# Start-up path and DMA traffic of a raw-Bass attention and MoE layer: stack loads, FFN weight loads, the first q/k split and the final-norm slots

A Trainium2 kernel in raw Bass, reviewed for correctness before it was run.

## The reference

~~~python
import numpy as np
import jax
import jax.numpy as jnp
def _softmax(x, axis=-1):
    return jax.nn.softmax(x, axis=axis)
def _gelu(x):
    return jax.nn.gelu(x, approximate=True)
def _silu(x):
    return jax.nn.silu(x)
def _sigmoid(x):
    return jax.nn.sigmoid(x)
def _layernorm(x, axis=-1, eps=1e-05):
    m = jnp.mean(x, axis=axis, keepdims=True)
    v = jnp.var(x, axis=axis, keepdims=True)
    return (x - m) / jnp.sqrt(v + eps)
def _scatter_add(tgt, idx, src, axis=0):
    return tgt.at[idx].add(src)
def _segment_sum(src, seg, n):
    return jax.ops.segment_sum(src, seg, n)
kernel_name = 'mk_sandwich_d1_jaxref_r8_d1a82f'
def setup_inputs(seed: int=0):
    np.random.seed(seed)
    _w = jnp.asarray
    def _L0_attn_setup():
        import jax, jax.numpy as jnp
        import numpy as np
        D_MODEL = 128
        N_HEADS = 16
        HEAD_DIM = D_MODEL // N_HEADS
        SCALE = HEAD_DIM ** (-0.5)
        MIN_VAL = jnp.finfo(jnp.float32).min
        def _split_heads(y):
            B, T, _ = y.shape
            return y.reshape(B, T, N_HEADS, HEAD_DIM).transpose(0, 2, 1, 3)
        key = jax.random.key(seed)
        ks = jax.random.split(key, 7)
        B, T = (1, 256)
        s = D_MODEL ** (-0.5)
        return {'x': jax.random.normal(ks[0], (B, T, D_MODEL), dtype=jnp.float32), 'Wq': jax.random.normal(ks[1], (D_MODEL, D_MODEL), dtype=jnp.float32) * s, 'Wk1': jax.random.normal(ks[2], (D_MODEL, D_MODEL), dtype=jnp.float32) * s, 'Wk2': jax.random.normal(ks[3], (D_MODEL, D_MODEL), dtype=jnp.float32) * s, 'Wv': jax.random.normal(ks[4], (D_MODEL, D_MODEL), dtype=jnp.float32) * s, 'Wo': jax.random.normal(ks[5], (D_MODEL, D_MODEL), dtype=jnp.float32) * s, 'lambda_logit': jnp.zeros((N_HEADS,), dtype=jnp.float32)}
    _L0_attn_in = _L0_attn_setup()
    def _L0_ffn_setup():
        import jax, jax.numpy as jnp
        import numpy as np
        DIM = 128
        HIDDEN = 512
        E = 8
        K = 2
        def _ffn_hidden(h, multiple_of=32):
            h = int(2 * h / 3)
            return multiple_of * ((h + multiple_of - 1) // multiple_of)
        EXP_HID = _ffn_hidden(HIDDEN)
        SH_HID = _ffn_hidden(HIDDEN // 2)
        def _swiglu(t, a, b, c):
            return jax.nn.silu(t @ a) * (t @ c) @ b
        key = jax.random.key(seed)
        ks = jax.random.split(key, 8)
        def xavier(k, shape, fan_in, fan_out):
            lim = np.sqrt(6.0 / (fan_in + fan_out)).astype(np.float32)
            return jax.random.uniform(k, shape, jnp.float32, -lim, lim)
        return {'x': jax.random.normal(ks[0], (2, 256, DIM), jnp.float32), 'gate_w': xavier(ks[1], (E, DIM), DIM, E), 'w1': xavier(ks[2], (E, DIM, EXP_HID), DIM, EXP_HID), 'w2': xavier(ks[3], (E, EXP_HID, DIM), EXP_HID, DIM), 'w3': xavier(ks[4], (E, DIM, EXP_HID), DIM, EXP_HID), 'sw1': xavier(ks[5], (DIM, SH_HID), DIM, SH_HID), 'sw2': xavier(ks[6], (SH_HID, DIM), SH_HID, DIM), 'sw3': xavier(ks[7], (DIM, SH_HID), DIM, SH_HID)}
    _L0_ffn_in = _L0_ffn_setup()
    _d = {'L0_attn_x': _L0_attn_in['x'], 'L0_attn_Wq': _L0_attn_in['Wq'], 'L0_attn_Wk1': _L0_attn_in['Wk1'], 'L0_attn_Wk2': _L0_attn_in['Wk2'], 'L0_attn_Wv': _L0_attn_in['Wv'], 'L0_attn_Wo': _L0_attn_in['Wo'], 'L0_attn_lambda_logit': _L0_attn_in['lambda_logit'], 'L0_ffn_gate_w': _L0_ffn_in['gate_w'], 'L0_ffn_w1': _L0_ffn_in['w1'], 'L0_ffn_w2': _L0_ffn_in['w2'], 'L0_ffn_w3': _L0_ffn_in['w3'], 'L0_ffn_sw1': _L0_ffn_in['sw1'], 'L0_ffn_sw2': _L0_ffn_in['sw2'], 'L0_ffn_sw3': _L0_ffn_in['sw3']}
    _x0 = _d['L0_attn_x']
    _d['L0_attn_x'] = jax.random.normal(jax.random.fold_in(jax.random.key(seed), 1), (8, 512, 128), dtype=_x0.dtype)
    del _x0
    return _d
def reference(L0_attn_x, L0_attn_Wq, L0_attn_Wk1, L0_attn_Wk2, L0_attn_Wv, L0_attn_Wo, L0_attn_lambda_logit, L0_ffn_gate_w, L0_ffn_w1, L0_ffn_w2, L0_ffn_w3, L0_ffn_sw1, L0_ffn_sw2, L0_ffn_sw3):
    def _L0_attn_ref(x, Wq, Wk1, Wk2, Wv, Wo, lambda_logit):
        import jax, jax.numpy as jnp
        import numpy as np
        D_MODEL = 128
        N_HEADS = 16
        HEAD_DIM = D_MODEL // N_HEADS
        SCALE = HEAD_DIM ** (-0.5)
        MIN_VAL = jnp.finfo(jnp.float32).min
        def _split_heads(y):
            B, T, _ = y.shape
            return y.reshape(B, T, N_HEADS, HEAD_DIM).transpose(0, 2, 1, 3)
        B, T, _ = x.shape
        q = _split_heads(x @ Wq.T)
        k1 = _split_heads(x @ Wk1.T)
        k2 = _split_heads(x @ Wk2.T)
        v = _split_heads(x @ Wv.T)
        s1 = jnp.einsum('bhqd,bhkd->bhqk', q, k1) * SCALE
        s2 = jnp.einsum('bhqd,bhkd->bhqk', q, k2) * SCALE
        causal = jnp.arange(T)[None, :] <= jnp.arange(T)[:, None]
        s1 = jnp.where(causal[None, None], s1, MIN_VAL)
        s2 = jnp.where(causal[None, None], s2, MIN_VAL)
        attn_exp = jax.nn.softmax(s1, axis=-1)
        attn_noise = jax.nn.softmax(s2, axis=-1)
        lam = jax.nn.sigmoid(lambda_logit)[None, :, None, None]
        attn = attn_exp - lam * attn_noise
        denom = jnp.maximum(jnp.sum(jnp.abs(attn), axis=-1, keepdims=True), 1e-06)
        attn = attn / denom
        out = jnp.einsum('bhqk,bhkd->bhqd', attn, v)
        out = out.transpose(0, 2, 1, 3).reshape(B, T, D_MODEL)
        return out @ Wo.T
    def _L0_ffn_ref(x, gate_w, w1, w2, w3, sw1, sw2, sw3):
        import jax, jax.numpy as jnp
        import numpy as np
        DIM = 128
        HIDDEN = 512
        E = 8
        K = 2
        def _ffn_hidden(h, multiple_of=32):
            h = int(2 * h / 3)
            return multiple_of * ((h + multiple_of - 1) // multiple_of)
        EXP_HID = _ffn_hidden(HIDDEN)
        SH_HID = _ffn_hidden(HIDDEN // 2)
        def _swiglu(t, a, b, c):
            return jax.nn.silu(t @ a) * (t @ c) @ b
        B, S, D = x.shape
        xt = x.reshape(-1, D)
        T = xt.shape[0]
        logits = xt @ gate_w.T
        scores = jax.nn.softmax(logits, axis=-1)
        topk_w, topk_i = jax.lax.top_k(scores, K)
        comb = jnp.zeros((T, E), x.dtype).at[jnp.arange(T)[:, None], topk_i].add(topk_w)
        y = jnp.zeros_like(xt)
        for e in range(E):
            y = y + comb[:, e:e + 1] * _swiglu(xt, w1[e], w2[e], w3[e])
        y = y.reshape(B, S, D)
        return y + _swiglu(x, sw1, sw2, sw3)
    x = L0_attn_x
    x = x + _layernorm(_L0_attn_ref(_layernorm(x, axis=-1), L0_attn_Wq, L0_attn_Wk1, L0_attn_Wk2, L0_attn_Wv, L0_attn_Wo, L0_attn_lambda_logit), axis=-1)
    x = x + _layernorm(_L0_ffn_ref(_layernorm(x, axis=-1), L0_ffn_gate_w, L0_ffn_w1, L0_ffn_w2, L0_ffn_w3, L0_ffn_sw1, L0_ffn_sw2, L0_ffn_sw3), axis=-1)
    return x
_drawn_inputs = setup_inputs
def setup_inputs(seed=0):
    import zlib
    import numpy as np
    out = dict(_drawn_inputs(seed))
    spreads = {'L0_attn_lambda_logit': (0.0, 0.1)}
    factors = {}
    for name, (base, spread) in spreads.items():
        noise = np.random.default_rng([zlib.crc32(name.encode()), seed]).standard_normal(out[name].shape)
        drawn = base * np.exp(spread * noise) if base else spread * noise
        out[name] = jnp.asarray(drawn.astype(out[name].dtype))
    for name, factor in factors.items():
        out[name] = (out[name] * factor).astype(out[name].dtype)
    return out
~~~

## The kernel before

This version passed the check below.

Parts that the change does not touch are left out, as marked.

~~~python
import concourse.bass as bass
from concourse import mybir
from contextlib import ExitStack
def diff_attention_moe_layer(nc, x, Wq, Wk1, Wk2, Wv, Wo, lam, gate_w, w1, w2, w3, sw1, sw2, sw3, out):
    fp32, bf16 = mybir.dt.float32, mybir.dt.bfloat16
    ALU, ACT, AX = mybir.AluOpType, mybir.ActivationFunctionType, mybir.AxisListType
    B, T, D = x.shape
    P = 128
    H = lam.shape[0]
    HD = D // H
    NJ = T // P
    G = 4
    NG = H // G
    STEPS = NJ * NG
    SLOTS = STEPS * G
    E, _, HID = w1.shape
    SH = sw1.shape[1]
    SCALE = float(HD) ** -0.5
    EPS = 1e-5
    PARTS = 3
    KR = PARTS * PARTS * HD
    RING = 3
    groups = [[P, SH - P]] + [[P, P, HID - 2 * P] for _ in range(E)]
    chunks = [(e, c, rows) for e, ch in enumerate(groups) for c, rows in enumerate(ch)]
    NC, NI, HT = len(chunks), 2 * len(chunks), T // 2
    items = [(e, c, rows, half) for e, c, rows in chunks for half in range(2)]
    NE = len(groups)
    first_item = [min(k for k in range(NI) if items[k][0] == e) for e in range(NE)]
    last_item = [max(k for k in range(NI) if items[k][0] == e) for e in range(NE)]
    T1, T2, WO, T4, LOGITS = (2, 1), (2, 2), (2, 3), (0, 0), (0, 1)
    TAIL_FILLS = (T1, T2, WO, T4, LOGITS)
    def plan(rate):
        item_at, down_at, k, credit, waiting = {}, {}, 0, 1.0, []
        for s in range(FIRST_SLOT, SLOTS):
            n, i = s // G, s % G
            credit = min(credit + rate * (BASE + n // NG + 1), 3.0)
            if waiting and waiting[0][1] + DOWN_LAG <= s and (n % NG, i) not in TAIL_FILLS:
                down_at[s] = waiting.pop(0)[0]
                continue
            item_at[s] = []
            while k < NI and credit >= 1.0 and len(item_at[s]) < 2:
                if waiting and waiting[0][0] <= items[k][0] - 2:
                    break
                item_at[s].append(k)
                credit -= 1.0
                if k in last_item:
                    waiting.append((items[k][0], s))
                k += 1
        return item_at, down_at, k == NI and not waiting
    FIRST_SLOT, DOWN_LAG, BASE, LAST_DOWN = 17, 3, 1.0, 59
    rate = 0.05
    while not plan(rate)[2] or max(plan(rate)[1]) > LAST_DOWN:
        rate += 0.005
    item_at, down_at, _ = plan(rate)
    slot_of = {k: s for s, ks in item_at.items() for k in ks}
    down_slot = {e: s for s, e in down_at.items()}
    gate_at = {s + 1: ks for s, ks in item_at.items()}
    comb_at = {s + 1: e for s, e in down_at.items()}
    assert all(slot_of[first_item[e + 2]] > down_slot[e] for e in range(NE - 2))
    FINAL_STATS, FINAL_APPLY = 61, 63
    V_SLOT = 8
    N1_SLOT, QK_SLOTS, SPLIT_SLOTS = 9, (10, 12, 14), (15, 20, 25)
    STATS_SLOT, APPLY_SLOT = 4, 7
    scratch = nc.dram_tensor("qk_parts", (3, PARTS, HD, H, T), bf16).ap()
    ctx = ExitStack()
    with ctx:
        def sb(name, shape, dt=fp32):
            return ctx.enter_context(nc.sbuf_tensor(name, shape, dt))
        def bank(name):
            return ctx.enter_context(nc.psum_tensor(name, [P, 512], fp32))
        def sem(name):
            return ctx.enter_context(nc.semaphore(name))
        GR = 6
        stacks = [sb(n, [KR, H, T], bf16) for n in ("q_stack", "k1_stack", "k2_stack")]
        ex = sb("ex", [P, 2, 2, G, T])
        xb = sb("xb", [P, G, T])
        xT = sb("xT", [P, G, T])
        vpad = sb("vpad", [P, NJ, H, 32])
        w1s, w3s = sb("w1s", [P, NC, P]), sb("w3s", [P, NC, P])
        w2s = sb("w2s", [P, NC, P])
        gact = sb("gact", [P, 2, 3, T])
        th, prod = sb("th", [P, GR, HT]), sb("prod", [P, GR, HT])
# ... lines 83 to 85 left out
        xin, n1T, xres = sb("xin", [P, NJ, D]), sb("n1T", [P, T]), sb("xres", [P, NJ, D])
        qf = sb("qf", [P, 3, T])
        parts = sb("parts", [P, PARTS, T], bf16)
        osb = sb("osb", [P, NG, P])
        on = sb("on", [P, H, HD])
        ao, n2, onT = (osb[:, i, :] for i in range(3))
        wT = sb("wT", [P, 5, P])
# ... lines 93 to 98 left out
        Z = sb("Z", [P, 2, 2, G])
# ... lines 100 to 110 left out
        cgt, keep = sb("cgt", [P, NJ]), sb("keep", [P, NJ, E])
        fence_cell, xres_cell, pool_cell = (sb(f"{n}_cell", [P, 1]) for n in ("fence", "xres", "pool"))
        x_cell = sb("x_cell", [P, G])
        wload = xT[:, 0:2, :].rearrange("p a b -> p (a b)")
        S = [bank(f"S{i}") for i in range(RING)]
        TB, OB, HA, HB, YB = bank("TB"), bank("OB"), bank("HA"), bank("HB"), bank("YB")
        names = """
        ld_w ld_ffn ld_x ld_xres ld_lam pool_consts lam_exp
        s_full s_free nm_ready last_exps x_ready t_full t_evac
        proj_full proj_evac o_full o_evac  y_full h_full h1c_ready acc_done n2t_ready n2_ready
        st_in st_att st_x1 st_out rs_in rs_att rs_x1 rs_out n1_ready xin_free xres_free
        parts_ready parts_stored parts_free stack_in_use stack_free logits_ready gexp_ready
        out_ready out_stored dve_chain pool_chain pe_setup
        qf_mono p_mono y_mono g_mono""".split()
        q = {n: sem(n) for n in names}
        stack_loaded = [sem(f"stack_loaded{g}") for g in range(NG)]
        q.update({f"stack_loaded{g}": s for g, s in enumerate(stack_loaded)})
        class Tally:
            def __init__(self, eng, rings=()):
                self.eng, self.n = eng, {}
# ... lines 131 to 147 left out
        Y_BODY = NE + 5 * NJ
        def y_base(b):
            return 0 if isinstance(b, int) and b == 0 else b * Y_BODY - (NE + 5 + 2)
        block = ctx.enter_context(nc.Block())
        def bodies(eng, f):
# ... lines 153 to 157 left out
        def fills(n):
            return [[0, 1]] if n // NG <= 1 else [[0], [1]]
        def x_buffer(m, attn):
            return xb if attn or m < STEPS - 1 else ex[:, m % 2, 0, :, :]
        H_RING = {True: 2, False: 4}
        def h_regions(k, attn):
            bank = ([HA, HB] if attn else [HA, HB, S[0], S[1]])[k % H_RING[attn]]
            return bank[:, 0:HT], bank[:, HT:T]
        def tail_block(n, i, attn, prev):
            back = 2 if n % NG == 0 else 1
            return (n // NG - back) % NJ, attn if n // NG >= back else prev
        FILLS = sum(G * len(fills(n)) for n in range(STEPS))
        assert FILLS % RING == 0
        first_fill = [sum(G * len(fills(m)) for m in range(n)) for n in range(STEPS)]
        @block.sync
        def _(sp):
            t = Tally(sp)
            def store_parts_and_stack(wait_free):
                for m in range(3):
                    t.wait("parts_ready")
                    for i in range(PARTS):
                        sp.dma_start(scratch[m, i].rearrange("d h t -> h d t"),
                                     parts[:, i, :]).then_inc(q["parts_stored"], 16)
                    t.wait("parts_stored", 16 * PARTS)
                    sp.sem_inc(q["parts_free"], 1)
                for g in range(NG):
                    if wait_free:
                        t.wait("stack_free")
                    hs = slice(G * g, G * (g + 1))
                    for i in range(PARTS):
                        for jj in range(PARTS):
                            r = (PARTS * i + jj) * HD
                            sp.dma_start(stacks[0][r:r + HD, hs, :],
                                         scratch[0, i, :, hs, :]).then_inc(stack_loaded[g], 16)
                        r = PARTS * i * HD
                        for m in (1, 2):
                            sp.dma_start(stacks[m][r:r + PARTS * HD, hs, :],
                                         scratch[m, :, :, hs, :].rearrange("i d h t -> (i d) h t")
                                         ).then_inc(stack_loaded[g], 16)
            def load_rows(dst, b):
                return sp.dma_start(dst[:, :, :], x[b].rearrange("(j p) d -> p j d", p=P)
                                    if isinstance(b, int) else
                                    x[bass.ds(b, 1)].rearrange("a (j p) d -> (a p) j d", p=P))
            load_rows(xin, 0).then_inc(q["ld_x"], 16)
            for i, w in enumerate((Wq, Wk1, Wk2, Wv, Wo)):
                sp.dma_start(wload[:, i * P:(i + 1) * P], w).then_inc(q["ld_w"], 16)
            sp.dma_start(wload[0:E, 5 * P:6 * P], gate_w).then_inc(q["ld_w"], 16)
            load_rows(xres, 0).then_inc(q["ld_xres"], 16)
            store_parts_and_stack(False)
            def body(b, attn, prev, nxt):
                if nxt:
                    t.wait("xin_free")
                    load_rows(xin, b + 1).then_inc(q["ld_x"], 16)
                if prev and attn:
                    t.wait("xres_free")
                    load_rows(xres, b).then_inc(q["ld_xres"], 16)
                if nxt:
                    t.wait("stack_in_use")
                    store_parts_and_stack(True)
                if prev:
                    t.wait("out_ready")
                    o = out[b - 1].rearrange("(j p) d -> p j d", p=P) if isinstance(b, int) else \
                        out[bass.ds(b - 1, 1)].rearrange("a (j p) d -> (a p) j d", p=P)
                    sp.dma_start(o, yacc[:, :, :]).then_inc(q["out_stored"], 16)
                t.rebase()
            t.rebase()
            bodies(sp, body)
        @block.gpsimd
        def _(pool):
            t = Tally(pool, [("parts_free", 1)])
            gp = nc.gpsimd
            pool.sem_inc(q["out_stored"], 16)
            def chain(ins):
                ins.then_inc(q["pool_chain"], 1)
                t.wait("pool_chain")
            def wait_mono(name, value):
                pool.wait_ge(q[name], value)
                pool.sem_inc(q["pool_chain"], 1)
                t.wait("pool_chain")
            def inv_sqrt(kind, cols, done):
                t.wait("st_" + kind)
                chain(gp.tensor_scalar(ve[kind][:, cols], mv[kind][:, cols, 1], EPS, 0.0, ALU.add, ALU.add))
                n = cols.stop - cols.start
                gp.tensor_tensor(rstd[kind][:, cols], ve[kind][:, cols], half[:, 0:n], ALU.pow).then_inc(done, 1)
            gp.memset(half[:], -0.5)
            gp.memset(ident[:], 0.0)
            chain(gp.memset(maskf[:], 0.0))
            gp.affine_select(out=ident[:, :], in_=ident[:, :], compare_op=ALU.not_equal, fill=1.0, base=0,
                             pattern=[[-1, P]], channel_multiplier=1)
            gp.affine_select(out=maskf[:, :], in_=maskf[:, :], compare_op=ALU.is_ge, fill=-3.0e38, base=0,
                             pattern=[[-1, P]], channel_multiplier=1).then_inc(q["pool_consts"], 1)
            gp.memset(w1s[:], 0.0)
            chain(gp.memset(w3s[:], 0.0))
            for src, sh, dst in ((w1, sw1, w1s), (w3, sw3, w3s)):
                flat = dst[:, 2:, :].rearrange("p (e c) n -> p e (c n)", e=E)
                pool.dma_start(flat[:, :, 0:HID], src.rearrange("e d h -> d e h")).then_inc(q["ld_ffn"], 16)
                pool.dma_start(dst[:, 0:2, :].rearrange("p c n -> p (c n)")[:, 0:SH], sh).then_inc(q["ld_ffn"], 16)
            w2e = w2s[:, 2:, :].rearrange("p (e c) n -> p e c n", e=E)
            for e, ch in enumerate(groups):
                src = sw2 if e == 0 else w2[e - 1]
                for c, rows in enumerate(ch):
                    dst = w2s[0:rows, c, :] if e == 0 else w2e[0:rows, e - 1, c, :]
                    pool.dma_start(dst, src[c * P:c * P + rows, :]).then_inc(q["ld_ffn"], 16)
            inv_sqrt("in", slice(0, NJ), q["rs_in"])
            def split(b, m):
                t.wait("parts_free")
                wait_mono("qf_mono", 3 * b + (m + 1))
                chain(gp.tensor_scalar(parts[:, 0, :], qf[:, m, :], 1.0, 0.0, ALU.mult, ALU.add))
                chain(gp.tensor_tensor(qf[:, m, :], qf[:, m, :], parts[:, 0, :], ALU.subtract))
                chain(gp.tensor_scalar(parts[:, 1, :], qf[:, m, :], 1.0, 0.0, ALU.mult, ALU.add))
                gp.tensor_tensor(parts[:, 2, :], qf[:, m, :], parts[:, 1, :],
                                 ALU.subtract).then_inc(q["parts_ready"], 1)
            for m in range(3):
                split(0, m)
            t.rebase()
            def body(b, attn, prev, nxt):
                y, pb = y_base(b), p_base(b)
                for s in range(SLOTS):
                    n, i = s // G, s % G
                    _, tail = tail_block(n, i, attn, prev)
                    if tail and n % NG == 2 and i == 3:
                        inv_sqrt("att", slice(0, 1), q["rs_att"])
                    if tail and n % NG == 3 and i == 2:
                        inv_sqrt("x1", slice(0, 1), q["rs_x1"])
                    for k in gate_at.get(s, ()) if prev else ():
                        e, c, _, half = items[k]
                        pool.wait_ge(q["p_mono"], pb + (k + 1))
                        chain(gp.tensor_tensor(th[:, k % GR, :], th[:, k % GR, :], prod[:, k % GR, :], ALU.mult))
                        gp.tensor_tensor(gact[:, e % 2, c, half * HT:(half + 1) * HT], th[:, k % GR, :],
                                         prod[:, k % GR, :], ALU.add).then_inc(q["g_mono"], 1)
                    if prev and s in comb_at:
                        e = comb_at[s]
                        wait_mono("y_mono", y + (y_index(attn, prev, e) + 1))
                        if e == 0:
                            t.wait("out_stored", 16)
                            gp.tensor_scalar(yacc[:, :, :], yexp[:, 0, :, :], 1.0, 0.0, ALU.mult,
                                             ALU.add).then_inc(q["acc_done"], 1)
                        else:
                            chain(gp.memset(pool_cell[:, :], 0.0))
                            gp.tensor_tensor(yacc[:, :, :], yacc[:, :, :], yexp[:, e % 2, :, :],
                                             ALU.add).then_inc(q["acc_done"], 1)
                    if nxt and s == STATS_SLOT:
                        inv_sqrt("in", slice(0, NJ), q["rs_in"])
                    if nxt and s in SPLIT_SLOTS:
                        m = SPLIT_SLOTS.index(s)
                        split(b + 1, m)
                    if prev and s == FINAL_STATS:
                        inv_sqrt("out", slice(0, NJ), q["rs_out"])
                t.rebase()
            def y_index(attn, prev, e):
# ... lines 308 to 312 left out
                return count
            bodies(pool, body)
            pool.wait_ge(q["out_stored"], 16)
        @block.scalar
        def _(act):
            t = Tally(act)
            act.dma_start(nlam[:, :], lam.partition_broadcast(P)).then_inc(q["ld_lam"], 16)
            act.wait_ge(q["ld_lam"], 16)
# ... lines 321 to 323 left out
            nc.scalar.copy(maskb[:, :], maskf[:, :]).then_inc(q["pe_setup"], 1)
            def evac(dst, src):
                t.wait("t_full")
                return nc.scalar.copy(dst, src)
            evac(wT[:, 0:4, :].rearrange("p a b -> p (a b)"), TB[:, :]).then_inc(q["t_evac"], 1)
            t.wait("t_full")
            nc.scalar.copy(wT[:, 4, :], TB[:, 0:P])
            nc.scalar.copy(gT[:, :], TB[:, P:P + E]).then_inc(q["t_evac"], 1)
            def evac_proj(dst, src, done, scale=1.0):
                t.wait("proj_full")
                if scale == 1.0:
                    nc.scalar.copy(dst, src).then_inc(q[done], 1)
                else:
                    nc.scalar.mul(dst, src, scale).then_inc(q[done], 1)
            def evac_n1():
                evac_proj(n1T[:, :], HB[:, :], "proj_evac")
            def evac_qk(m):
                evac_proj(qf[:, m, :], (HA, HB)[m % 2][:, :], "qf_mono", SCALE if m == 0 else 1.0)
            evac_n1()
            for m in range(3):
                evac_qk(m)
            t.rebase()
            def exps(n, i, last):
                par, N = n % 2, P * (n // NG + 1)
                f = first_fill[n] + i * len(fills(n))
                for mats in fills(n):
                    t.wait("nm_ready")
                    for c, m in enumerate(mats):
                        ins = nc.scalar.activation(ex[:, par, m, i, 0:N], S[f % RING][:, c * N:(c + 1) * N],
                                                   ACT.Exp, bias=nm[:, par, i, m:m + 1], scale=1.0,
                                                   accum_out=Z[:, par, m, i:i + 1])
                    ins.then_inc(q["last_exps"] if last and f >= FILLS - RING else q["s_free"], 1)
                    f += 1
            def evac_x(n, i):
                N = P * (n // NG + 1)
                evac(xT[:, i, 0:N], TB[:, 0:N]).then_inc(q["t_evac"], 1)
            def body(b, attn, prev, nxt):
                gb = p_base(b)
                for s in range(SLOTS):
                    n, i = s // G, s % G
                    if attn:
                        exps(n, i, not nxt)
                    haveC = attn if n >= 2 else prev
                    if haveC:
                        evac_x((n - 2) % STEPS, i)
# ... lines 369 to 371 left out
                    if attn and s == V_SLOT:
                        evac_proj(vpad[:, :, :, 0:HD].rearrange("p a b c -> p (a b) c"),
                                  HA[:, :].rearrange("p (a c) -> p a c", c=HD), "proj_evac")
                    if nxt and s == N1_SLOT:
                        evac_n1()
                    if nxt and s in QK_SLOTS:
                        evac_qk(QK_SLOTS.index(s))
                    for k in item_at.get(s, ()) if prev else ():
                        if k >= GR:
                            act.wait_ge(q["g_mono"], gb + (k - GR + 1))
# ... lines 382 to 393 left out
        def _(dve):
            t = Tally(dve)
            v = nc.vector
            def chain(ins):
                ins.then_inc(q["dve_chain"], 1)
                t.wait("dve_chain")
# ... lines 400 to 402 left out
            def after(mark):
                dve.wait_ge(q["dve_chain"], mark)
            def stats(kind, src, cols):
                for c, a in zip(cols, src):
                    m = note(v.bn_stats(bst[kind][:, c, :], a))
                after(m)
                for c in cols:
                    ins = v.bn_aggr(mv[kind][:, c, :], bst[kind][:, c, :])
                ins.then_inc(q["st_" + kind], 1)
            def normalise(dst, src, kind, c):
                return v.tensor_scalar(dst, src, mv[kind][:, c, 0:1], rstd[kind][:, c:c + 1],
                                       ALU.subtract, ALU.mult)
            v.memset(vpad[:], 0.0)
            chain(v.memset(keep[:], 1.0))
            chain(v.memset(keep[:, :, 0:1], 0.0))
            def fence():
                chain(v.memset(fence_cell[:, :], 0.0))
            def ln_in_stats():
                t.wait("ld_x", 16)
                stats("in", [xin[:, j, :] for j in range(NJ)], range(NJ))
            def ln_in_apply():
                t.wait("rs_in")
                for j in range(NJ):
                    ins = normalise(xin[:, j, :], xin[:, j, :], "in", j)
                ins.then_inc(q["n1_ready"], 1)
            ln_in_stats()
            ln_in_apply()
            dve.wait_ge(q["lam_exp"], 1)
            chain(v.tensor_scalar(nlam[:, :], nlam[:, :], 1.0, None, ALU.add))
            chain(v.reciprocal(nlam[:, :], nlam[:, :]))
            chain(v.tensor_scalar(nlam[:, :], nlam[:, :], -1.0, None, ALU.mult))
            t.rebase()
            def row_max(n, i):
                par, N = n % 2, P * (n // NG + 1)
                f = first_fill[n] + i * len(fills(n))
                for mats in fills(n):
                    t.wait("s_full")
                    v.tensor_reduce(nm[:, par, i, mats[0]:mats[-1] + 1],
                                    S[f % RING][:, 0:len(mats) * N].rearrange("p (m n) -> p m n", n=N),
                                    AX.X, ALU.max, negate=True).then_inc(q["nm_ready"], 1)
                    f += 1
            def coefs(m):
                par, g = m % 2, m % NG
                note(v.reciprocal(rz[:, :], Z[:, par, 1, :]))
                note(v.tensor_tensor(cz[:, :], nlam[:, G * g:G * g + G], Z[:, par, 0, :], ALU.mult))
                mark = note(v.tensor_scalar(zg[:, par, :], Z[:, par, 0, :], 1e-6, None, ALU.mult))
                after(mark)
                mark = note(v.tensor_tensor(nc_[:, :], cz[:, :], rz[:, :], ALU.mult))
                after(mark)
            def abs_sum(m, h, src):
                after(t.n["dve_chain"])
                note(v.tensor_reduce(sab[:, m % 2, h:h + 1], src[:, h, 0:P * (m // NG + 1)], AX.X, ALU.add,
                                     apply_absolute_value=True))
            def denominators(m):
                g = m % NG
                after(t.n["dve_chain"])
                note(v.tensor_tensor(den[:, G * g:G * g + G], sab[:, m % 2, :], zg[:, m % 2, :], ALU.max))
            def combine(m, h, dst):
                par, N = m % 2, P * (m // NG + 1)
                v.scalar_tensor_tensor(out=dst[:, h, 0:N], in0=ex[:, par, 1, h, 0:N],
                                       scalar=nc_[:, h:h + 1], in1=ex[:, par, 0, h, 0:N],
                                       op0=ALU.mult, op1=ALU.add).then_inc(q["x_ready"], 1)
            def tail_slot(n, i, jt):
# ... lines 466 to 468 left out
                if (n % NG, i) == T1:
                    after(t.n["dve_chain"])
                    t.wait("y_full")
                    v.tensor_tensor(on[:, :, :], YB[:, :].rearrange("p (h d) -> p h d", d=32)[:, :, 0:HD],
                                    rden[:, :].unsqueeze(2).broadcast_to([P, H, HD]),
                                    ALU.mult).then_inc(q["y_mono"], 1)
                if (n % NG, i) == T2:
# ... lines 476 to 482 left out
                if n % NG == 3 and i == 1:
                    t.wait("rs_att")
                    chain(normalise(ao[:, :], ao[:, :], "att", 0))
                    if jt == 0:
                        t.wait("ld_xres", 16)
                    chain(v.tensor_tensor(x1_new[:, jt, :], ao[:, :], xres[:, jt, :], ALU.add))
                    stats("x1", [x1_new[:, jt, :]], [0])
                if n % NG == 3 and i == 3:
# ... lines 491 to 504 left out
            def router_exp():
                fence()
                chain(v.tensor_reduce(lmx[:, :], lg[:, :, :], AX.X, ALU.max))
                v.tensor_tensor(lg[:, :, :], lg[:, :, :], lmx[:, :].unsqueeze(2).broadcast_to([P, NJ, E]),
                                ALU.subtract).then_inc(q["logits_ready"], 1)
            def router_top2():
                t.wait("gexp_ready")
                chain(v.tensor_reduce(se[:, :], sc[:, :, :], AX.X, ALU.add))
                chain(v.reciprocal(se[:, :], se[:, :]))
                chain(v.tensor_tensor(sc[:, :, :], sc[:, :, :], se[:, :].unsqueeze(2).broadcast_to([P, NJ, E]), ALU.mult))
                for j in range(NJ):
                    m = note(v.max(m8[:, j, :], sc[:, j, :]))
                after(m)
                second = m8[:, :, 1:2].broadcast_to([P, NJ, E])
                v.tensor_tensor(gtv[:, :, :], sc[:, :, :], second, ALU.is_gt)
                v.tensor_tensor(cgt[:, :], m8[:, :, 0], m8[:, :, 1], ALU.is_gt)
# ... lines 521 to 533 left out
            def body(b, attn, prev, nxt):
                for s in range(SLOTS):
# ... lines 536 to 557 left out
                    if prev and s in comb_at:
                        e = comb_at[s]
                        t.wait("y_full")
                        if e >= 2:
                            dve.wait_ge(q["acc_done"], e - 1)
                        dst = yexp[:, e % 2, :, :]
                        src = YB[:, :].rearrange("p (j d) -> p j d", j=NJ)
                        if e == 0:
                            v.tensor_copy(dst, src).then_inc(q["y_mono"], 1)
                        else:
                            v.tensor_tensor(dst, src, comb[:, :, e - 1:e].broadcast_to([P, NJ, D]),
# ... lines 569 to 581 left out
                    if prev and s == FINAL_STATS:
                        dve.wait_ge(q["acc_done"], NE)
                        t.next("acc_done", NE)
                        stats("out", [yacc[:, j, :] for j in range(NJ)], range(NJ))
# ... lines 586 to 592 left out
                t.rebase()
            bodies(dve, body)
        @block.tensor
        def _(pe):
            t = Tally(pe, [("t_evac", 1), ("s_free", RING)])
            mm, tr = nc.tensor.matmul, nc.tensor.transpose
            def t_fill_wait():
                t.wait("t_evac")
            def t_fill_keep():
                pe.wait_ge(q["t_evac"], t.n["t_evac"] + 1)
            pe.wait_ge(q["ld_w"], 6 * 16)
            pe.wait_ge(q["pe_setup"], 1)
            t_fill_wait()
            for i in range(4):
# ... lines 607 to 616 left out
            def project(m, b):
                bank, half_t = (HA, HB)[m % 2], T // 2
                if m == 2:
                    pe.wait_ge(q["qf_mono"], 3 * b + 1)
                first = mm(bank[:, 0:half_t], wT[:, m, :], n1T[:, 0:half_t], start=True, stop=True)
                if m == 0:
# ... lines 623 to 630 left out
            def scores(n, i, signal=None):
                j, h = n // NG, G * (n % NG) + i
                N = P * (j + 1)
                f = first_fill[n] + i * len(fills(n))
                for mats in fills(n):
                    t.wait("s_free")
                    for c, m in enumerate(mats):
                        first = mm(S[f % RING][:, c * N:(c + 1) * N], stacks[0][:, h, j * P:(j + 1) * P],
                                   stacks[1 + m][:, h, 0:N], start=True, stop=False)
                        if signal:
                            first.then_inc(q[signal], 1)
# ... lines 642 to 645 left out
                    f += 1
            def transposes(m, h, src, signal=None):
                t.wait("x_ready")
                t_fill_wait()
                for c in range(m // NG + 1):
                    last = tr(TB[:, c * P:(c + 1) * P], src[:, h, c * P:(c + 1) * P], ident[:, :])
                    if signal and c == 0:
                        last.then_inc(q[signal], 1)
# ... lines 654 to 658 left out
                    for i in range(G):
                        last = mm(OB[32 * i:32 * i + 32, g * P:(g + 1) * P], vpad[:, c, G * g + i, :],
                                  xT[:, i, c * P:(c + 1) * P], start=(c == 0), stop=(c == j))
                if g == NG - 1:
                    last.then_inc(q["o_full"], 1)
            def body(b, attn, prev, nxt):
                pb, yb = p_base(b), y_base(b)
                yn = 0
                def y_wait():
                    nonlocal yn
                    first = isinstance(b, int) and b == 0 and yn == 0
                    if not first:
                        pe.wait_ge(q["y_mono"], yb + yn)
                    yn += 1
                for s in range(SLOTS):
                    n, i = s // G, s % G
                    jt, tail = tail_block(n, i, attn, prev)
                    haveC = attn if n >= 2 else prev
                    haveD = attn if n >= 3 else prev
                    if attn:
                        if n < NG and i == 0:
                            t.wait(f"stack_loaded{n}", 16 * PARTS * (PARTS + 2))
                        scores(n, i, "stack_in_use" if nxt and n == NG - 1 and i == 0 else None)
                    if tail and (n % NG, i) == T1:
                        y_wait()
                        t.wait("o_evac")
                        for g in range(NG):
                            last = tr(YB[:, g * P:(g + 1) * P], osb[:, g, :], ident[:, :])
                        last.then_inc(q["y_full"], 1)
                    if tail and (n % NG, i) == T2:
                        y_wait()
                        tr(YB[:, 0:P], on[:, :, :].rearrange("p h d -> p (h d)"), ident[:, :]).then_inc(q["y_full"], 1)
                    if tail and (n % NG, i) == WO:
                        y_wait()
                        mm(YB[:, 0:D], onT[:, :], wT[:, 4, :], start=True, stop=True).then_inc(q["y_full"], 1)
                    if tail and (n % NG, i) == T4:
                        y_wait()
                        t.wait("n2_ready")
                        tr(YB[:, 0:P], n2[:, :], ident[:, :]).then_inc(q["y_full"], 1)
                    if tail and (n % NG, i) == LOGITS:
                        y_wait()
                        mm(YB[:, 0:E], n2T_new[:, jt * P:(jt + 1) * P], gT[:, :], start=True,
                           stop=True).then_inc(q["y_full"], 1)
                    if haveD and i == 0:
                        values((n - 3) % STEPS)
                    if haveC:
                        m = (n - 2) % STEPS
                        transposes(m, i, x_buffer(m, attn), "stack_free" if nxt and n >= STEPS - NG and i == 3 else None)
                    if attn and s == V_SLOT:
                        for j in range(NJ):
# ... lines 709 to 713 left out
                    if attn and s == QK_SLOTS[0]:
                        t.wait("proj_evac", 2 if nxt else 1)
                    if nxt and s in QK_SLOTS:
                        project(QK_SLOTS.index(s), b + 1)
                    if prev and s in down_at:
                        e = down_at[s]
                        y_wait()
                        pe.wait_ge(q["g_mono"], pb + (last_item[e] + 1))
                        for j in range(NJ):
                            for c, rows in enumerate(groups[e]):
                                last = mm(YB[:, j * P:(j + 1) * P], gact[0:rows, e % 2, c, j * P:(j + 1) * P],
                                          w2s[0:rows, first_item[e] // 2 + c, :],
                                          start=(c == 0), stop=(c == len(groups[e]) - 1))
                        last.then_inc(q["y_full"], 1)
                    for k in item_at.get(s, ()) if prev else ():
                        if k == 0:
                            t.wait("n2t_ready")
                            if nxt:
                                pe.wait_ge(q["qf_mono"], 3 * (b + 1) + 3)
                        if k >= H_RING[attn]:
                            pe.wait_ge(q["p_mono"], pb + (k + 1 - H_RING[attn]))
                        h1, h3 = h_regions(k, attn)
                        half = items[k][3]
                        n2_half = n2T[:, half * HT:(half + 1) * HT]
                        mm(h1, w1s[:, k // 2, :], n2_half, start=True, stop=True)
                        mm(h3, w3s[:, k // 2, :], n2_half, start=True, stop=True).then_inc(q["h_full"], 1)
                if attn and not prev:
                    pe.wait_ge(q["ld_ffn"], 16 * (4 + NC))
                t.rebase()
            bodies(pe, body)
_INS = ['L0_attn_x', 'L0_attn_Wq', 'L0_attn_Wk1', 'L0_attn_Wk2', 'L0_attn_Wv', 'L0_attn_Wo', 'L0_attn_lambda_logit',
        'L0_ffn_gate_w', 'L0_ffn_w1', 'L0_ffn_w2', 'L0_ffn_w3', 'L0_ffn_sw1', 'L0_ffn_sw2', 'L0_ffn_sw3']
_OUT = ((8, 512, 128), 'float32')
def kernel(**inputs):
    import numpy as _np
    import concourse.bacc as _bacc
    from concourse import mybir as _mybir
    from concourse.bass_utils import run_bass_kernel_spmd as _run
    nc = _bacc.Bacc("TRN2", target_bir_lowering=False, num_devices=1)
    arrays, args = {}, []
    for name in _INS:
        a = _np.ascontiguousarray(inputs[name])
        arrays[name] = a
        args.append(nc.dram_tensor(name, a.shape, _mybir.dt.from_np(a.dtype), kind="ExternalInput").ap())
    out = nc.dram_tensor("out", _OUT[0], _mybir.dt.from_np(_np.dtype(_OUT[1])), kind="ExternalOutput").ap()
    diff_attention_moe_layer(nc, *args, out)
    r = _run(nc, [arrays], core_ids=[0])
    return r.results[0]["out"]
~~~

## The change

The change shortens the start of the kernel and thins out its DMA traffic. Replicated rows of the q and k stacks now come from broadcast DRAM sources, five DMAs per head group instead of fifteen. The FFN weights load from the SP queue during the first body, with only their padding columns zeroed on GpSimd. The first batch's three-way bf16 split moves from GpSimd to VectorE, and the final layer norm runs one slot earlier.

~~~diff
--- before.py
+++ after.py
@@ -56,9 +56,9 @@
     down_slot = {e: s for s, e in down_at.items()}
     gate_at = {s + 1: ks for s, ks in item_at.items()}
     comb_at = {s + 1: e for s, e in down_at.items()}
     assert all(slot_of[first_item[e + 2]] > down_slot[e] for e in range(NE - 2))
-    FINAL_STATS, FINAL_APPLY = 61, 63
+    FINAL_STATS, FINAL_APPLY = 60, 62
     V_SLOT = 8
     N1_SLOT, QK_SLOTS, SPLIT_SLOTS = 9, (10, 12, 14), (15, 20, 25)
     STATS_SLOT, APPLY_SLOT = 4, 7
     scratch = nc.dram_tensor("qk_parts", (3, PARTS, HD, H, T), bf16).ap()
@@ -184,17 +184,16 @@
                     if wait_free:
                         t.wait("stack_free")
                     hs = slice(G * g, G * (g + 1))
                     for i in range(PARTS):
-                        for jj in range(PARTS):
-                            r = (PARTS * i + jj) * HD
-                            sp.dma_start(stacks[0][r:r + HD, hs, :],
-                                         scratch[0, i, :, hs, :]).then_inc(stack_loaded[g], 16)
                         r = PARTS * i * HD
-                        for m in (1, 2):
-                            sp.dma_start(stacks[m][r:r + PARTS * HD, hs, :],
-                                         scratch[m, :, :, hs, :].rearrange("i d h t -> (i d) h t")
-                                         ).then_inc(stack_loaded[g], 16)
+                        sp.dma_start(stacks[0][r:r + PARTS * HD, hs, :],
+                                     scratch[0, i, :, hs, :].unsqueeze(0).broadcast_to([PARTS, HD, G, T])
+                                     ).then_inc(stack_loaded[g], 16)
+                    for m in (1, 2):
+                        sp.dma_start(stacks[m][:, hs, :],
+                                     scratch[m, :, :, hs, :].rearrange("j d h t -> (j d) h t").unsqueeze(0)
+                                     .broadcast_to([PARTS, PARTS * HD, G, T])).then_inc(stack_loaded[g], 16)
             def load_rows(dst, b):
                 return sp.dma_start(dst[:, :, :], x[b].rearrange("(j p) d -> p j d", p=P)
                                     if isinstance(b, int) else
                                     x[bass.ds(b, 1)].rearrange("a (j p) d -> (a p) j d", p=P))
@@ -203,12 +202,22 @@
                 sp.dma_start(wload[:, i * P:(i + 1) * P], w).then_inc(q["ld_w"], 16)
             sp.dma_start(wload[0:E, 5 * P:6 * P], gate_w).then_inc(q["ld_w"], 16)
             load_rows(xres, 0).then_inc(q["ld_xres"], 16)
             store_parts_and_stack(False)
+            def load_ffn_weights():
+                for src, sh, dst in ((w1, sw1, w1s), (w3, sw3, w3s)):
+                    flat = dst[:, 2:, :].rearrange("p (e c) n -> p e (c n)", e=E)
+                    sp.dma_start(flat[:, :, 0:HID], src.rearrange("e d h -> d e h")).then_inc(q["ld_ffn"], 16)
+                    sp.dma_start(dst[:, 0:2, :].rearrange("p c n -> p (c n)")[:, 0:SH], sh).then_inc(q["ld_ffn"], 16)
+                for k, (e, c, rows) in enumerate(chunks):
+                    src = sw2 if e == 0 else w2[e - 1]
+                    sp.dma_start(w2s[0:rows, k, :], src[c * P:c * P + rows, :]).then_inc(q["ld_ffn"], 16)
             def body(b, attn, prev, nxt):
                 if nxt:
                     t.wait("xin_free")
                     load_rows(xin, b + 1).then_inc(q["ld_x"], 16)
+                if not prev:
+                    load_ffn_weights()
                 if prev and attn:
                     t.wait("xres_free")
                     load_rows(xres, b).then_inc(q["ld_xres"], 16)
                 if nxt:
@@ -223,9 +232,9 @@
             t.rebase()
             bodies(sp, body)
         @block.gpsimd
         def _(pool):
-            t = Tally(pool, [("parts_free", 1)])
+            t = Tally(pool, [("parts_free", -2)])
             gp = nc.gpsimd
             pool.sem_inc(q["out_stored"], 16)
             def chain(ins):
                 ins.then_inc(q["pool_chain"], 1)
@@ -245,20 +254,11 @@
             gp.affine_select(out=ident[:, :], in_=ident[:, :], compare_op=ALU.not_equal, fill=1.0, base=0,
                              pattern=[[-1, P]], channel_multiplier=1)
             gp.affine_select(out=maskf[:, :], in_=maskf[:, :], compare_op=ALU.is_ge, fill=-3.0e38, base=0,
                              pattern=[[-1, P]], channel_multiplier=1).then_inc(q["pool_consts"], 1)
-            gp.memset(w1s[:], 0.0)
-            chain(gp.memset(w3s[:], 0.0))
-            for src, sh, dst in ((w1, sw1, w1s), (w3, sw3, w3s)):
-                flat = dst[:, 2:, :].rearrange("p (e c) n -> p e (c n)", e=E)
-                pool.dma_start(flat[:, :, 0:HID], src.rearrange("e d h -> d e h")).then_inc(q["ld_ffn"], 16)
-                pool.dma_start(dst[:, 0:2, :].rearrange("p c n -> p (c n)")[:, 0:SH], sh).then_inc(q["ld_ffn"], 16)
-            w2e = w2s[:, 2:, :].rearrange("p (e c) n -> p e c n", e=E)
-            for e, ch in enumerate(groups):
-                src = sw2 if e == 0 else w2[e - 1]
-                for c, rows in enumerate(ch):
-                    dst = w2s[0:rows, c, :] if e == 0 else w2e[0:rows, e - 1, c, :]
-                    pool.dma_start(dst, src[c * P:c * P + rows, :]).then_inc(q["ld_ffn"], 16)
+            for dst in (w1s, w3s):
+                gp.memset(dst[:, 1, SH - P:P], 0.0).then_inc(q["ld_ffn"], 1)
+                gp.memset(dst[:, 4::3, HID - 2 * P:P], 0.0).then_inc(q["ld_ffn"], 1)
             inv_sqrt("in", slice(0, NJ), q["rs_in"])
             def split(b, m):
                 t.wait("parts_free")
                 wait_mono("qf_mono", 3 * b + (m + 1))
@@ -266,10 +266,8 @@
                 chain(gp.tensor_tensor(qf[:, m, :], qf[:, m, :], parts[:, 0, :], ALU.subtract))
                 chain(gp.tensor_scalar(parts[:, 1, :], qf[:, m, :], 1.0, 0.0, ALU.mult, ALU.add))
                 gp.tensor_tensor(parts[:, 2, :], qf[:, m, :], parts[:, 1, :],
                                  ALU.subtract).then_inc(q["parts_ready"], 1)
-            for m in range(3):
-                split(0, m)
             t.rebase()
             def body(b, attn, prev, nxt):
                 y, pb = y_base(b), p_base(b)
                 for s in range(SLOTS):
@@ -426,8 +424,17 @@
                     ins = normalise(xin[:, j, :], xin[:, j, :], "in", j)
                 ins.then_inc(q["n1_ready"], 1)
             ln_in_stats()
             ln_in_apply()
+            for m in range(3):
+                dve.wait_ge(q["qf_mono"], m + 1)
+                if m:
+                    dve.wait_ge(q["parts_free"], m)
+                chain(v.tensor_copy(parts[:, 0, :], qf[:, m, :]))
+                chain(v.tensor_tensor(qf[:, m, :], qf[:, m, :], parts[:, 0, :], ALU.subtract))
+                chain(v.tensor_copy(parts[:, 1, :], qf[:, m, :]))
+                v.tensor_tensor(parts[:, 2, :], qf[:, m, :], parts[:, 1, :],
+                                ALU.subtract).then_inc(q["parts_ready"], 1)
             dve.wait_ge(q["lam_exp"], 1)
             chain(v.tensor_scalar(nlam[:, :], nlam[:, :], 1.0, None, ALU.add))
             chain(v.reciprocal(nlam[:, :], nlam[:, :]))
             chain(v.tensor_scalar(nlam[:, :], nlam[:, :], -1.0, None, ALU.mult))
@@ -676,9 +683,9 @@
                     haveC = attn if n >= 2 else prev
                     haveD = attn if n >= 3 else prev
                     if attn:
                         if n < NG and i == 0:
-                            t.wait(f"stack_loaded{n}", 16 * PARTS * (PARTS + 2))
+                            t.wait(f"stack_loaded{n}", 16 * (PARTS + 2))
                         scores(n, i, "stack_in_use" if nxt and n == NG - 1 and i == 0 else None)
                     if tail and (n % NG, i) == T1:
                         y_wait()
                         t.wait("o_evac")
@@ -737,9 +744,9 @@
                         n2_half = n2T[:, half * HT:(half + 1) * HT]
                         mm(h1, w1s[:, k // 2, :], n2_half, start=True, stop=True)
                         mm(h3, w3s[:, k // 2, :], n2_half, start=True, stop=True).then_inc(q["h_full"], 1)
                 if attn and not prev:
-                    pe.wait_ge(q["ld_ffn"], 16 * (4 + NC))
+                    pe.wait_ge(q["ld_ffn"], 16 * (4 + NC) + 4)
                 t.rebase()
             bodies(pe, body)
 _INS = ['L0_attn_x', 'L0_attn_Wq', 'L0_attn_Wk1', 'L0_attn_Wk2', 'L0_attn_Wv', 'L0_attn_Wo', 'L0_attn_lambda_logit',
         'L0_ffn_gate_w', 'L0_ffn_w1', 'L0_ffn_w2', 'L0_ffn_w3', 'L0_ffn_sw1', 'L0_ffn_sw2', 'L0_ffn_sw3']
~~~

## The check

The check is the build for the chip, then a run in the instruction-level simulator with its race detector on. The run must end, and the outputs must be finite and agree with the reference within bounds. The ways it can end:

A. it passes
B. a data race: two accesses to the same memory (SBUF, PSUM or DRAM) that nothing orders, a PSUM bank conflict among them
C. a semaphore race: a wait that different increments can meet, or an increment or clear that is not ordered with a wait and can change what the wait sees
D. deadlock or hang: instructions wait on each other for ever, whether the build finds the cycle, the simulator stops, or the run times out
E. NaN or inf turns up in an output or on the way
F. wrong values: finite, but they differ from the reference by more than the check allows
G. a read of memory that was never written or still holds another tile's data, or an access out of bounds
H. the build refuses the kernel: no space, an operand or instruction that the hardware rules do not allow, or a check of the builder such as low-precision accumulation
I. the chip stops the program with an error

## The review, before the run

**Stack loads.** `stacks[0]` rows 24i..24i+23 receive `scratch[0, i]` three times. `stacks[1]` and `stacks[2]` receive all 24 part rows three times over 72 partitions. Both match the old layout. The DMA operands differ in rank, but the existing `parts_stored` store already pairs [16, 8, 512] with [128, 512]. The Trainium skill's DMA page allows a source to repeat; a leading broadcast of 3 only limits the engines used. Each group issues 3 + 2 = 5 DMAs, and PE waits `16 * (PARTS + 2)` = 80. Safe.

**FFN weights.** SH = 192 and HID = 352.
- Chunk 1 is loaded in columns 0..63 and zeroed in 64..127.
- Chunks 4, 7, ..., 25 are loaded in 0..95 and zeroed in 96..127.
- The memsets and DMAs are byte-disjoint and together cover everything PE reads.
- `w2s[0:rows, k, :]` uses the same chunk index as `first_item[e] // 2 + c`.
- `ld_ffn` collects 30 × 16 from DMAs and 4 × 1 from GpSimd. PE waits for 484, the full sum, so no subset can meet it.
- `if not prev` appears to hold only for body 0, the body that ends with PE's wait.

**Final slots.** `LAST_DOWN` is 59, so the last `comb_at` is at most 60. Both DVE and GpSimd run the combine before `FINAL_STATS` within slot 60. GpSimd then runs `out` at 60 and `x1` at 62. DVE waits `rs_att` at 61, `rs_out` at 62 and `rs_x1` at 63. No cycle.

**First split on DVE, data.**
- ACT's write of `qf` is covered by `qf_mono >= m + 1`.
- Each dependent pair goes through `chain`.
- `parts` is reused only after `parts_free >= m`, which SP raises after the stores land.
- ACT's overwrite of `qf` at slot 10 follows the split through `parts_ready`, `stack_loaded`, the scores and `nm_ready`.
- To raise `qf_mono` to 3, PE and ACT need nothing that DVE does in or after the split, and SP's `parts_free` needs only DVE's earlier splits, so the new waits form no cycle.
- The rounding steps are the same.

**First split on DVE, semaphore `parts_free`.** This place deserves the least trust. Semaphores waited on by several engines are named `_mono` and are not reset: `qf_mono`, `p_mono`, `y_mono`, `g_mono`. Most of the others belong to one consumer's `Tally`, whose `rebase()` evidently subtracts the consumed count so that each body can count from zero. `parts_free` was such a semaphore, with GpSimd as its only waiter. Three splits took its tally from -1 to 2, and GpSimd subtracted 2 only after its own wait for 2.

Now DVE waits for 1 and then 2 on it. GpSimd starts with `("parts_free", -2)`, a tally of 2, and reaches `t.rebase()` right after `inv_sqrt("in", ...)`, which needs only `st_in`. If the constructor stores the count at once, that rebase subtracts 2 with nothing ordering it after DVE's `dve.wait_ge(q["parts_free"], m)`.

- If rebase first waits for 2, SP's second increment releases GpSimd's subtraction and DVE's m = 2 wait together. If the subtraction wins, DVE sees 0. The third increment needs DVE's third split, so DVE would never proceed.
- If rebase does not wait, the subtraction lands at 0. It then takes 2 from a semaphore that has not been raised, which is a fault too.
- If the ring credit is applied only at the first `t.wait`, the prologue rebase skips it. Body 0 then waits for 3, and the code is correct.

The body of `Tally` is not shown. An entry in `self.n` at construction is the plainer reading, and no visible line orders GpSimd's subtraction behind DVE's second wait.

**Smaller risks.** These are the strided slice `4::3`, mixed +1 and +16 increments on one DMA semaphore, and a detector that treats strided regions as ranges. `out_stored` already mixes engine and DMA increments.

Chances: A 0.34, B 0.04, C 0.36, D 0.17, E 0.01, F 0.02, G 0.01, H 0.04, I 0.01.

Forecast: C

## The result

The version failed with a semaphore race.

~~~text
SemaphoreRace: Pool (I-307) decrements semaphore 137:parts_free from 2 to 0 and is not ordered after DVE (I-3388)'s wait for it >= 2, which this update can make false again: on hardware the wait may pass before that, after it, or never.
~~~

## The repair

A later version passed the same check. Against the failing version:

~~~diff
--- before.py
+++ after.py
@@ -51,19 +51,19 @@
     rate = 0.05
     while not plan(rate)[2] or max(plan(rate)[1]) > LAST_DOWN:
         rate += 0.005
     item_at, down_at, _ = plan(rate)
     slot_of = {k: s for s, ks in item_at.items() for k in ks}
     down_slot = {e: s for s, e in down_at.items()}
     gate_at = {s + 1: ks for s, ks in item_at.items()}
     comb_at = {s + 1: e for s, e in down_at.items()}
     assert all(slot_of[first_item[e + 2]] > down_slot[e] for e in range(NE - 2))
-    FINAL_STATS, FINAL_APPLY = 60, 62
+    FINAL_STATS, FINAL_APPLY = 61, 63
     V_SLOT = 8
     N1_SLOT, QK_SLOTS, SPLIT_SLOTS = 9, (10, 12, 14), (15, 20, 25)
     STATS_SLOT, APPLY_SLOT = 4, 7
     scratch = nc.dram_tensor("qk_parts", (3, PARTS, HD, H, T), bf16).ap()
     ctx = ExitStack()
     with ctx:
         def sb(name, shape, dt=fp32):
             return ctx.enter_context(nc.sbuf_tensor(name, shape, dt))
         def bank(name):
@@ -113,19 +113,19 @@
         x_cell = sb("x_cell", [P, G])
         wload = xT[:, 0:2, :].rearrange("p a b -> p (a b)")
         S = [bank(f"S{i}") for i in range(RING)]
         TB, OB, HA, HB, YB = bank("TB"), bank("OB"), bank("HA"), bank("HB"), bank("YB")
         names = """
         ld_w ld_ffn ld_x ld_xres ld_lam pool_consts lam_exp
         s_full s_free nm_ready last_exps x_ready t_full t_evac
         proj_full proj_evac o_full o_evac  y_full h_full h1c_ready acc_done n2t_ready n2_ready
         st_in st_att st_x1 st_out rs_in rs_att rs_x1 rs_out n1_ready xin_free xres_free
-        parts_ready parts_stored parts_free stack_in_use stack_free logits_ready gexp_ready
+        parts_ready parts_stored parts_free first_parts_free stack_in_use stack_free logits_ready gexp_ready
         out_ready out_stored dve_chain pool_chain pe_setup
         qf_mono p_mono y_mono g_mono""".split()
         q = {n: sem(n) for n in names}
         stack_loaded = [sem(f"stack_loaded{g}") for g in range(NG)]
         q.update({f"stack_loaded{g}": s for g, s in enumerate(stack_loaded)})
         class Tally:
             def __init__(self, eng, rings=()):
                 self.eng, self.n = eng, {}
                 for name, depth in rings:
@@ -173,19 +173,22 @@
         def _(sp):
             t = Tally(sp)
             def store_parts_and_stack(wait_free):
                 for m in range(3):
                     t.wait("parts_ready")
                     for i in range(PARTS):
                         sp.dma_start(scratch[m, i].rearrange("d h t -> h d t"),
                                      parts[:, i, :]).then_inc(q["parts_stored"], 16)
                     t.wait("parts_stored", 16 * PARTS)
-                    sp.sem_inc(q["parts_free"], 1)
+                    if wait_free or m == 2:
+                        sp.sem_inc(q["parts_free"], 1)
+                    else:
+                        sp.sem_inc(q["first_parts_free"], 1)
                 for g in range(NG):
                     if wait_free:
                         t.wait("stack_free")
                     hs = slice(G * g, G * (g + 1))
                     for i in range(PARTS):
                         r = PARTS * i * HD
                         sp.dma_start(stacks[0][r:r + PARTS * HD, hs, :],
                                      scratch[0, i, :, hs, :].unsqueeze(0).broadcast_to([PARTS, HD, G, T])
                                      ).then_inc(stack_loaded[g], 16)
@@ -227,19 +230,19 @@
                     t.wait("out_ready")
                     o = out[b - 1].rearrange("(j p) d -> p j d", p=P) if isinstance(b, int) else \
                         out[bass.ds(b - 1, 1)].rearrange("a (j p) d -> (a p) j d", p=P)
                     sp.dma_start(o, yacc[:, :, :]).then_inc(q["out_stored"], 16)
                 t.rebase()
             t.rebase()
             bodies(sp, body)
         @block.gpsimd
         def _(pool):
-            t = Tally(pool, [("parts_free", -2)])
+            t = Tally(pool)
             gp = nc.gpsimd
             pool.sem_inc(q["out_stored"], 16)
             def chain(ins):
                 ins.then_inc(q["pool_chain"], 1)
                 t.wait("pool_chain")
             def wait_mono(name, value):
                 pool.wait_ge(q[name], value)
                 pool.sem_inc(q["pool_chain"], 1)
                 t.wait("pool_chain")
@@ -422,19 +425,19 @@
                 t.wait("rs_in")
                 for j in range(NJ):
                     ins = normalise(xin[:, j, :], xin[:, j, :], "in", j)
                 ins.then_inc(q["n1_ready"], 1)
             ln_in_stats()
             ln_in_apply()
             for m in range(3):
                 dve.wait_ge(q["qf_mono"], m + 1)
                 if m:
-                    dve.wait_ge(q["parts_free"], m)
+                    dve.wait_ge(q["first_parts_free"], m)
                 chain(v.tensor_copy(parts[:, 0, :], qf[:, m, :]))
                 chain(v.tensor_tensor(qf[:, m, :], qf[:, m, :], parts[:, 0, :], ALU.subtract))
                 chain(v.tensor_copy(parts[:, 1, :], qf[:, m, :]))
                 v.tensor_tensor(parts[:, 2, :], qf[:, m, :], parts[:, 1, :],
                                 ALU.subtract).then_inc(q["parts_ready"], 1)
             dve.wait_ge(q["lam_exp"], 1)
             chain(v.tensor_scalar(nlam[:, :], nlam[:, :], 1.0, None, ALU.add))
             chain(v.reciprocal(nlam[:, :], nlam[:, :]))
             chain(v.tensor_scalar(nlam[:, :], nlam[:, :], -1.0, None, ALU.mult))
~~~

## Which parts matter

Each of these was run through the same check:

- the repair without its part at lines 60 to 60 (from `FINAL_STATS, FINAL_APPLY = 60, 62`) of the failing version: passed the check
- only the part of the repair at lines 236 to 236 (from `t = Tally(pool, [("parts_free", -2)])`) of the failing version: failed with a data race ("RaceCondition: Single-core race (core 0) / READ(parts) without proper synchronization with prior op WRITE(parts) which is Pool instruction #23, but this READ is only synchronized with Pool instructions through #22. The current op is SDMA packets on HWDGE queue of SP (qSPDynamicHW) engines 0,1,2,3,4,5,6,7,8,9,10,11,12,13,14,15 (#68 on engine 0). / Prior Instruction I-329 :  PL TensorScalarPtr wait:S[pool_chain]>=6 out=[dt.bfloat16@parts_set:[[1536, 128], [1, 512]]] in=[dt.float32@qf_set+512:[[1536, 128], [1, 512]], 1, 0] op0=AluOpType.mult reverse0=False ")
- the repair without its part at lines 182 to 182 (from `sp.sem_inc(q["parts_free"], 1)`) of the failing version: deadlocked ("DeadlockException: Deadlock detected! / simulate(): machine quiescent with 56 timeline(s) still parked — deadlock: /   core 0 I-1489: parked on DeviceAcquire { device: Engine { engine: Activation, component: WAIT_STAGE }, role: OTHER, parts: DeviceParts { mask: 65535, mode: 0 } }")
- the repair without its part at lines 236 to 236 (from `t = Tally(pool, [("parts_free", -2)])`) of the failing version: deadlocked ("DeadlockException: Deadlock detected! / simulate(): machine quiescent with 48 timeline(s) still parked — deadlock: /   core 0 I-135: parked on SemWait { wait: SyncWait { sync_type: semaphore, id: 139, ant_name: Some("stack_in_use"), wait_mode: sem_ge_imm, wait_value: Some(1), wait_reg: None }, receive_overhead_ns: 0 }")
- the repair without its part at lines 431 to 431 (from `dve.wait_ge(q["parts_free"], m)`) of the failing version: deadlocked ("DeadlockException: Deadlock detected! / simulate(): machine quiescent with 56 timeline(s) still parked — deadlock: /   core 0 I-1489: parked on DeviceAcquire { device: Engine { engine: Activation, component: WAIT_STAGE }, role: OTHER, parts: DeviceParts { mask: 65535, mode: 0 } }")
- only the part of the repair at lines 60 to 60 (from `FINAL_STATS, FINAL_APPLY = 60, 62`) of the failing version: failed with a semaphore race, as before

## Why

**The fault.** The prologue split moves to DVE. DVE then waits on `parts_free` with `dve.wait_ge(q["parts_free"], m)`, for 1 and then for 2. GpSimd still keeps the books of the same semaphore. `t = Tally(pool, [("parts_free", -2)])` pretends that GpSimd has consumed two increments, so its first `t.rebase()` takes 2 off. In the old version that subtraction followed GpSimd's own wait for 2 in program order. Now the wait for 2 is on another engine.

**Order of events.** GpSimd reaches the rebase right after `inv_sqrt("in", slice(0, NJ), q["rs_in"])`, which needs only `st_in`. That is early: DVE's `ln_in_apply()` itself needs the `rs_in` that this gives, and the parts come only after it. Yet the message shows the decrement "from 2 to 0". So the rebase apparently waits until the count is there before it subtracts. The body of `Tally` is not printed, so this is an inference.

SP's second `sp.sem_inc(q["parts_free"], 1)` therefore releases two things at once: GpSimd's subtraction and DVE's wait at m = 2. Nothing orders them. If the subtraction comes first, DVE sees 0. The third increment cannot help, because SP makes it only after DVE's third split.

DVE's wait for 1 is not at risk. The second increment needs DVE's second split, which follows that wait. That fits the message, which names only the wait for 2.

**The repair.** It has four connected pieces:
- a new semaphore, `first_parts_free`;
- SP's first two prologue increments sent there;
- DVE's wait moved there;
- a plain `Tally(pool)`.

`first_parts_free` is only ever raised. `parts_free` gets one prologue increment, from m = 2, which meets GpSimd's first wait in body 0. GpSimd has nothing to subtract from it in the prologue. No decrement of `parts_free` can falsify another engine's wait any more, since only GpSimd waits on it, so this is a cure.

The runs of parts show that the pieces belong together:
- **Only the plain `Tally(pool)`:** a data race. All three prologue increments are still in `parts_free` when body 0 starts, so GpSimd's waits for 1, 2 and 3 there are already met. GpSimd's write from `qf_set+512`, which is m = 1, is then not ordered against SP's read of `parts`.
- **Without SP's change:** deadlock. DVE waits at m = 1 for `first_parts_free`, which nobody raises.
- **Without DVE's change:** deadlock. DVE waits at m = 1 for `parts_free >= 1`. In its m = 1 trip, before that increment at m == 2, SP waits for `parts_ready`, which DVE gives only after its wait.
- **Without the `Tally` change:** deadlock. GpSimd would need 2 in the prologue rebase, but `parts_free` reaches 1. SP then sits in the body at `t.wait("stack_in_use")`. PE signals that only at n = NG - 1, and PE's progress appears to depend on the body's `rs_in`, which GpSimd never gives. Part of that chain lies in lines not printed.

Dropping the new name alone was not run.

**Unrelated.** The return to `FINAL_STATS, FINAL_APPLY = 61, 63` has no part in the fault. The repair without it passed, and it alone left the semaphore race. The stack loads and FFN loads are unchanged in the passing version.

**Not settled.** The exact text of `rebase` is not shown.

## On a chip

Yes: if GpSimd's subtraction lands before DVE's wait for 2 has passed, DVE waits for ever, because the next increment needs DVE's own third split, and the kernel hangs. This rests on the code and the tool message, and on the Trainium skill's "Trainium Architecture — The Big Picture", which says that the engines run in parallel and synchronise only through semaphores.

## The review in hindsight

The forecast and the cause were right. The deciding step was to ask who consumes `parts_free` now: the review noted that GpSimd had been its "only waiter", and that "no visible line orders GpSimd's subtraction behind DVE's second wait."

Its first branch, "If rebase first waits for 2, SP's second increment releases GpSimd's subtraction and DVE's m = 2 wait together", fits the message's decrement from 2 to 0, and it correctly said that the third increment cannot rescue DVE.

The 0.34 left on A matches the one branch that the review calls correct, in which the credit is applied late. That hung on the left-out body of `Tally`, so the hedge was fair.

The dismissals also held. The stack loads, the FFN weight loads and the `ld_ffn` count survive unchanged in the version that passed. The repair without its `FINAL_STATS` part passed too, so slots 60 and 62 pass the check.

## What to carry to other kernels

When work moves from one engine to another, move the semaphore bookkeeping with it: list every wait, increment and decrement of each semaphore the work used. A decrement is safe only if it is ordered after every wait it can make false, and program order alone can give that only on the engine that waits. Keeping the arithmetic right with an initial credit does not keep the order. Giving the one-off phase its own semaphore worked here with the increments, the wait and the initial count all changed together; leaving out any one of the three failed the check.
